# A change to a kernel

A Trainium2 kernel in raw Bass. Each change is traced through the code before it is run; then its result is given, and at the end why.

## The inputs

From the reference program:

~~~python
kernel_name = 'mk_flamingo_gated_d1_seqx_r2_0bf9e9'
~~~

The reference program's inputs, by name, type and shape:

~~~text
x: float32 [16, 256, 1024]
ctx_512: float32 [16, 256, 256]
g_xattn: float32 [1]
g_ffn: float32 [1]
L0_ffn_w_cls: float32 [64, 1024]
L0_ffn_bias: float32 [64]
L0_ffn_w_gate_up: float32 [32, 1024, 1024]
L0_ffn_w_down: float32 [32, 512, 1024]
~~~

## The kernel

This version passes the check below. Parts that the changes do not touch are left out, as marked.

~~~python
from contextlib import ExitStack
import concourse.bass as bass
from concourse import mybir
F32 = mybir.dt.float32
F16 = mybir.dt.float16
I32 = mybir.dt.int32
U32 = mybir.dt.uint32
ALU = mybir.AluOpType
ACT = mybir.ActivationFunctionType
AXX = mybir.AxisListType.X
P = 128
D = 32
G = 4
KV = 8
NH = G * KV
S = 256
T2 = S // P
H = NH * D
KB = H // P
NROUTED = 32
NALL = 64
TOPK = 8
CAP = 512
CT = CAP // P
# ... lines 25 to 29 left out
XS_SCALE = 64.0
C_SCALE = 16.0
W_SCALE = 256.0
A_SCALE = 32.0
# ... lines 34 to 40 stand in the diff
BLOCK_ORDER = (1, 2, 3, 0)
Y_BANK = (4, 0, 2, 4)
FREE = 2
Y_FREE = 8
class Tally:
    def __init__(self, engine, sem, base=0):
        self.engine, self.sem, self.base, self.n = engine, sem, base, 0
    def add(self, instruction):
        instruction.then_inc(self.sem, 1)
        self.n += 1
        return self.base + self.n
    def wait(self, value=None):
        self.engine.wait_ge(self.sem, self.base + self.n if value is None else value)
    def close(self, steps):
        assert self.n == steps, (self.n, steps)
def gated_block_kernel(nc, x, ctx_512, g_xattn, g_ffn, w_cls, bias, w_gate_up, w_down, out, nb=16, ne=NROUTED):
# ... lines 57 to 68 left out
    with ExitStack() as whole:
# ... lines 70 to 72 left out
        def sem(name):
            return whole.enter_context(nc.semaphore(name))
# ... lines 75 to 78 left out
        first = ExitStack()
        stack.append(first)
        x1 = sb("x1", [P, T2, H])
# ... lines 82 to 85 left out
        cx = sb("cx", [P, T2, KV, D])
        kd = sb("kd", [P, T2, KV, 96], F16)
# ... lines 88 to 91 left out
        xn = sb("xn", [P, T2, H])
# ... lines 93 to 98 left out
        x2 = sb("x2", [P, T2, H])
        xs = sb("xs", [P, T2, 2, H], F16)
        xt = sb("xt", [P, 2, T2, KB, P], F16)
        wc = sb("wc", [P, KB, 2, NALL], F16)
        stats = sb("stats", [P, 2, T2, 2, 6])
        mv = sb("mv", [P, 2, T2, 2])
        veps = sb("veps", [P, 2, T2])
        rstd = sb("rstd", [P, 2, T2])
        nmr = sb("nmr", [P, 2, T2])
# ... lines 108 to 119 left out
        token = sb("token", [P, T2, TOPK])
# ... lines 121 to 138 left out
        coef = sb("coef", [P, T2, NROUTED])
        pos = sb("pos", [P, T2, NROUTED])
        place = sb("place", [P, T2, NROUTED])
        carry = sb("carry", [P, NROUTED])
        hot = sb("hot", [P, T2, TOPK, NROUTED])
        pick = sb("pick", [P, 2, T2, TOPK, NROUTED])
        picked = sb("picked", [P, 2, T2 * TOPK])
        dest = sb("dest", [P, 2, T2 * TOPK], I32)
        entry = sb("entry", [P, 2, T2 * TOPK, 2], I32)
# ... lines 148 to 173 left out
        x1_in, cx_in, xr_in = sem("x1_in"), sem("cx_in"), sem("xr_in")
# ... lines 175 to 178 left out
        lists_out = [sem("lists_out0"), sem("lists_out1")]
# ... lines 180 to 189 left out
        pool_order = sem("pool_order")
# ... lines 191 to 199 left out
        khi_ready = sem("khi_ready")
        kd_ready = sem("kd_ready")
        x_full = sem("x_full")
# ... lines 203 to 208 left out
        o_full, o_free = sem("o_full"), sem("o_free")
        x2_ready = sem("x2_ready")
        xhi_ready = sem("xhi_ready")
        xs_ready = sem("xs_ready")
# ... lines 213 to 218 stand in the diff
        gt_full, gt_free = sem("gt_full"), sem("gt_free")
        gu_full = sem("gu_full")
        sg_ready, a32_ready = sem("sg_ready"), sem("a32_ready")
        ahi_ready, alo_ready = sem("ahi_ready"), sem("alo_ready")
        y_full, y_free = sem("y_full"), sem("y_free")
        def on(b, lag):
            return not isinstance(b, int) or 0 <= b + lag < nb
        def at_step(b, n):
            return isinstance(b, int) and b == n
        def fills_of(step):
            lag = {"K": 1, "Q": 2, "M": 1, "X": -2, "L": -2, "C": -2}
# ... lines 230 to 234 left out
        def of_p(b, name):
            return nth_fill(b - 1, name)
# ... lines 237 to 257 left out
        def nth_norm1(b):
            return 2 * b - 2 + (max(0, 3 - b) if isinstance(b, int) else 0)
        def nth_norm2(b):
            return 2 * b + 5 - (max(0, b + 4 - nb) if isinstance(b, int) else 0)
        def loops(eng, step, hinted=None, lead=3):
            for b in range(-2, lead):
                step(b, b % 2)
            trips = (nb - 3 - lead) // 2
            with (nc.Fori(0, trips, engines=[hinted], hint_back_edge=True) if hinted else eng.Fori(0, trips)) as i:
                step(2 * i + lead, 1)
                step(2 * i + lead + 1, 0)
            for b in range(nb - 3, nb + 3):
# ... lines 270 to 275 stand in the diff
            step(0, 0, False)
            with eng.Fori(0, (ne - 4) // 2) as i:
                step(2 * i + 1, 1, False)
# ... lines 279 to 286 left out
        def _(sp):
            sp.dma_start(gates[:, 0:1], g_xattn.rearrange("(a b) -> a b", a=1).to_broadcast([P, 1])).then_inc(small_in, 16)
            sp.dma_start(gates[:, 1:2], g_ffn.rearrange("(a b) -> a b", a=1).to_broadcast([P, 1])).then_inc(small_in, 16)
            sp.dma_start(bias_b[:], bias.rearrange("(a b) -> a b", a=1).to_broadcast([P, NALL])).then_inc(small_in, 16)
# ... lines 291 to 293 left out
            def load_x(b):
                if not is_first(b):
                    sp.wait_ge(xq_ready, 2 * b)
                sp.dma_start(x1[:], x_v[b]).then_inc(x1_in, 16)
            def load_c(b):
                if not is_first(b):
                    sp.wait_ge(kd_ready, b)
                sp.dma_start(cx[:], c_v[b].rearrange("p t (k d) -> p t k d", d=D)).then_inc(cx_in, 16)
            def q_rows(b, par, hf):
                sp.wait_ge(qlo_ready, 4 * b + 2 * hf + 2)
                for c, src in ((0, qh), (1, qh), (2, ql)):
                    for g in range(G):
                        sp.dma_start(qs[32 * c:32 * c + 32, par, head(4 * hf, g):head(4 * hf, g) + 4, :],
                                     src[32 * g:32 * g + 32, hf]).then_inc(q_in[hf], 16)
            def load_v(b, par):
                if not (isinstance(b, int) and b < 2):
                    sp.wait_ge(v_full, 8 * (b - 1))
                for t in range(T2):
                    sp.dma_start(vf[:, par, t, :, 0:D],
                                 c_v[b][:, t].rearrange("p (k d) -> p k d", d=D)).then_inc(v_in, 16)
            def maxima_rows(b, par, hf):
# ... lines 315 to 317 left out
                for part in range(2):
                    sp.dma_start(qs[96 + part:97 + part, par, hs:hs + NH // 2, :],
                                 mrow[16 * part:16 * part + 16, hf, :]).then_inc(mrow_in[hf], 16)
# ... lines 321 to 324 left out
            def store_x2(b):
                sp.wait_ge(x2_ready, b + 1)
                sp.dma_start(o_v[b], x2[:]).then_inc(x2_out, 16)
            def store_pairs(b):
                sp.wait_ge(xs_ready, 2 * b + 2)
                sp.dma_start(pairs_v[b], xs[:].rearrange("p t a h -> p t (a h)")).then_inc(pairs_out, 16)
            def step(b, par):
# ... lines 332 to 351 left out
                if at_step(b, nb - 1):
                    sp.wait_ge(q_in[1], 192 * nb)
                    sp.wait_ge(x_full, of_p(nb - 1, "K1"))
                    for i in range(4):
                        weights(0, i)
                if at_step(b, nb):
                    sp.wait_ge(t_full, 32 * nb)
# ... lines 359 to 381 left out
            for half_out in lists_out:
                sp.wait_ge(half_out, 8 * T2 * TOPK * nb)
            sp.wait_ge(stage1, 4)
            sp.wait_ge(x2_out, 16 * nb)
            sp.wait_ge(pairs_out, 16 * nb)
# ... lines 387 to 410 left out
        def _(pool):
            def const(ins):
                ins.then_inc(pool_order, 1)
                pool_n[0] += 1
                pool.wait_ge(pool_order, pool_n[0])
# ... lines 416 to 440 left out
            n0 = pool_n[0]
            def carry_wait(n):
                pool.wait_ge(pool_order, n0 + n)
                pool.tensor_tensor(spare[:, 2:3], spare[:, 3:4], spare[:, 3:4], ALU.mult).then_inc(pool_order, 1)
            def power(which, n):
                pool.wait_ge(var_ready, n)
                pool.tensor_tensor(rstd[:, which], veps[:, which], half[:], ALU.pow).then_inc(rstd_ready, 1)
            def norm1(b):
                power(0, nth_norm1(b))
            def norm2(b):
                power(1, nth_norm2(b))
            def low_q(b, k):
                taken, n = q_taken(b, f"Q{k}")
                pool.wait_ge(taken, n)
                pool.tensor_tensor(ql[:, k // 2, 2 * (k % 2):2 * (k % 2) + 2], qf[:, k % 2],
# ... lines 456 to 463 stand in the diff
            def scatter(b, par, n0, n1):
                if n0 == 0:
# ... lines 466 to 472 stand in the diff
                        in_=entry[:, par, n, :], in_offset=None, bounds_check=NROUTED * CAP - 1,
# ... lines 474 to 484 stand in the diff
                        norm2(b - 1)
                    if kv == 3 and at_step(b, nb):
# ... lines 487 to 499 stand in the diff
                        low_q(b + 2, 3)
            loops(pool, step, lead=5)
            for half_out in lists_out:
                pool.wait_ge(half_out, 8 * T2 * TOPK * nb)
            pool.memset(slots[:], 0).then_inc(stage1, 1)
            pool.wait_ge(stage1, 4)
            pool.wait_ge(pairs_out, 16 * nb)
            pool.wait_ge(x2_out, 16 * nb)
            pool.wait_ge(xg_clear, 1)
            n0 += carries(nb + 3)
            def gather(e, par):
# ... lines 511 to 513 left out
                carry_wait(e if isinstance(e, int) and e < 2 else (CT + 1) * (e - 2) + 2)
                for c in range(CT):
                    pool.indirect_dma_start(
                        out=xg[:, c].rearrange("p a h -> p (a h)"), out_offset=None, in_=pairs,
                        in_offset=bass.IndirectOffsetOnAxis(ap=gslots[:, par, c, 0:1].bitcast(U32), axis=0),
                        bounds_check=ntok - 1, oob_is_err=False).then_inc(first_in[c] if is_first(e) else gathered, 16)
            def add(e, par, last):
                pool.wait_ge(slots_in[par], 8 * e + 16 if par == 0 else 8 * (e + 1))
                if not is_first(e):
                    pool.wait_ge(added, 16 * CT * e)
                for i, c in enumerate(BLOCK_ORDER):
                    pool.wait_ge(y_free, 8 * e + 2 * (i + 1) + Y_FREE)
                    carry_wait((CT + 1) * e + i + 3 - (max(0, e + 3 - ne) if isinstance(e, int) else 0))
                    pool.indirect_dma_start(
                        out=o_rows, out_offset=bass.IndirectOffsetOnAxis(ap=slots[:, par, c, 0:1].bitcast(U32), axis=0),
                        in_=ys[:, c, :], in_offset=None, bounds_check=ntok - 1, oob_is_err=False,
                        compute_op=ALU.add).then_inc(added, 16)
# ... lines 531 to 539 left out
        def _(act):
            act.wait_ge(small_in, 64)
            act.activation(tgate[:], gates[:], ACT.Tanh).then_inc(setup_act, 1)
            act.activation(wcpair[:, 0, :], wcraw, ACT.Copy, scale=W_SCALE).then_inc(setup_act, 1)
            act.wait_ge(consts, 2)
            def norm_q(b, t):
                if t == 0:
                    act.wait_ge(nmr_ready, nth_norm1(b))
                    if not is_first(b):
# ... lines 549 to 569 stand in the diff
                act.activation(ks[0:96, par, 4 * u:4 * u + 4, :].rearrange("p k s -> p (k s)"), ps_x16[x][0:96, :],
                               ACT.Copy).then_inc(x_free[x], 1)
            def q_stack(b, k):
                act.wait_ge(x_full, of_q(b, f"Q{k}"))
                if k % 2 == 0 and not is_first(b):
                    act.wait_ge(q_in[k // 2], 192 * b)
                if not (is_first(b) and k < 2):
                    act.wait_ge(qlo_ready, 4 * b + k - 1)
                x = x_bank(f"Q{k}", b - 2)
                rows = ps_x[x].rearrange("p (k s) -> p k s", k=2)
                act.activation(qh[:, k // 2, 2 * (k % 2):2 * (k % 2) + 2], rows, ACT.Copy)
                act.activation(qf[:, k % 2], rows, ACT.Copy).then_inc(x_free[x], 1)
            def m_rows(b, hf):
                act.wait_ge(x_full, fill_m(b, hf))
                if not is_first(b):
                    act.wait_ge(mrow_in[hf], 32 * b)
                x = x_bank(f"M{hf}", step_p(b, f"M{hf}"))
                act.activation(mrow[:, hf, :], ps_x16[x][0:32, 0:S], ACT.Copy).then_inc(x_free[x], 1)
            def x_stack(b, u):
                act.wait_ge(x_full, of_r(b, f"X{u}"))
                x = x_bank(f"X{u}", step_r(b, f"X{u}"))
                act.activation(xt[:, u % 2, u // 2].rearrange("p k s -> p (k s)"), ps_x16[x],
                               ACT.Copy).then_inc(x_free[x], 1)
            def router_exp(b):
                act.wait_ge(lneg_ready, b + 1)
                for t in range(T2):
                    act.activation(lexp[:, t], lg[:, t], ACT.Exp, bias=lneg[:, t:t + 1],
                                   scale=1.0 / (XS_SCALE * W_SCALE)).then_inc(lexp_ready, 1)
            def exps(b, kv, tt):
# ... lines 599 to 601 left out
                for pr in range(2):
                    act.wait_ge(t_full, 32 * b + 4 * kv + 2 * tt + pr + 1)
                    act.activation(prob[:, u, 512 * pr:512 * pr + 512], ps_t[:, pr], ACT.Exp,
                                   scale=1.0 / (XS_SCALE * C_SCALE * float(D) ** 0.5)).then_inc(t_free, 1)
            def take_heads(b, kv):
# ... lines 607 to 610 left out
                act.activation(ot[:, kv % 2], ps_v, ACT.Copy).then_inc(v_free, 1)
            def gu_hi(e, j, h):
# ... lines 613 to 616 left out
                act.activation(wgu[:, j % 2, h, 0], wraw[:, j, h * HALF:(h + 1) * HALF], ACT.Copy,
                               scale=W_SCALE).then_inc(wgu_hi, 1)
            def dn_hi(e, n2):
                act.wait_ge(w_in[FB + n2], 32 * (e + 1))
                if not is_first(e):
                    act.wait_ge(y_full, 8 * e)
                act.activation(wdn[:, n2, 0], wraw[:, FB + n2], ACT.Copy, scale=W_SCALE).then_inc(wdn_hi, 1)
            def step(b, par):
                for kv in range(KV):
                    if on(b, 0):
# ... lines 627 to 660 stand in the diff
            act.wait_ge(lexp_ready, 2 * nb)
            act.activation(tgate[:, 0:1], tgate[:, 1:2], ACT.Copy).then_inc(stage1, 1)
            act.wait_ge(stage1, 4)
            act.activation(tgate[:, 0:1], tgate[:, 1:2], ACT.Copy).then_inc(y_free, Y_FREE)
            def silu(e, j):
# ... lines 666 to 668 left out
                act.activation(sg[:, j % 2], ps_gu[:, j % 2, 0], ACT.Silu, scale=1.0 / (XS_SCALE * W_SCALE)).then_inc(sg_ready, 1)
            def act_hi(e, j):
# ... lines 671 to 674 left out
                act.activation(apair[:, 0, j], a32[:, j % 2], ACT.Copy).then_inc(ahi_ready, 1)
            def y_out(e, par, i, n2):
# ... lines 677 to 680 left out
                act.activation(ys[:, c, n2 * 512:(n2 + 1) * 512], psum[:, Y_BANK[i] + n2, :], ACT.Copy,
                               scale=slots[:, par, c, 1:2].bitcast(F32)).then_inc(y_free, 1)
# ... lines 683 to 700 left out
        def _(dve):
            setup = Tally(dve, dve_order)
            def link(ins, tally):
                tally.add(ins)
                tally.wait()
            dve.wait_ge(setup_act, 2)
            dve.tensor_copy(tg_at[:], tgate[:, 0:1]).then_inc(setup_dve, 1)
            dve.tensor_scalar(tg_ff[:], tgate[:, 1:2], ROUTE_SCALE / (A_SCALE * W_SCALE), None, ALU.mult).then_inc(setup_dve, 1)
            dve.scalar_tensor_tensor(out=wcpair[:, 1, :], in0=wcraw, scalar=W_SCALE, in1=wcpair[:, 0, :],
                                     op0=ALU.mult, op1=ALU.subtract).then_inc(setup_dve, 1)
            for u in range(2):
                dve.wait_ge(wc_t, u + 1)
                dve.tensor_copy(wc[:, :, u, :], ps_x16[0][:, 0:KB * NALL].rearrange("p (k e) -> p k e", k=KB)).then_inc(setup_dve, 1)
            dve.wait_ge(consts, 2)
# ... lines 715 to 724 stand in the diff
                    tally.add(dve.bn_aggr(mv[:, which, t], stats[:, which, t]))
                tally.wait()
                scale = XS_SCALE ** -2
                dve.tensor_scalar(veps[:, which], mv[:, which, :, 1], scale, LN_EPS * scale, ALU.mult, ALU.add).then_inc(var_ready, 1)
            def norm_shift(which, n):
# ... lines 730 to 738 stand in the diff
                                         in0=cx[:].rearrange("p t k d -> p (t k) d"), scalar=C_SCALE,
                                         in1=kd[:, :, :, 0:D].rearrange("p t k d -> p (t k) d"),
                                         op0=ALU.mult, op1=ALU.subtract).then_inc(kd_ready, 1)
            def maxima(b, kv, t):
                for pr in range(2):
                    n = 32 * b + 4 * kv + 2 * t + pr
                    dve.wait_ge(s_full, n + 1)
                    if kv % 4 == 0 and t == 0 and pr == 0 and not is_first(b):
# ... lines 747 to 750 left out
            def max_pairs(b, hf, tally):
                dve.wait_ge(s_free, 32 * b + 16 * (hf + 1))
                if not is_first(b):
                    dve.wait_ge(x_full, fill_m(b - 1, hf))
                src = mx[:, :, hf * 16:hf * 16 + 16]
                link(dve.tensor_scalar(mpair[:, hf, :, 0, :], src, -1.0 / M_SCALE, None, ALU.mult), tally)
                dve.scalar_tensor_tensor(out=mpair[:, hf, :, 1, :], in0=src, scalar=-1.0 / M_SCALE,
                                         in1=mpair[:, hf, :, 0, :], op0=ALU.mult, op1=ALU.subtract).then_inc(mpair_ready, 1)
            def heads_out(b, kv, tally):
                dve.wait_ge(o_full, 8 * b + kv + 1)
                link(dve.reciprocal(recip[:], ps_o[:, :, :, D]), tally)
                dve.tensor_tensor(at[:, :, G * kv:G * kv + G, :], ps_o[:, :, :, 0:D],
                                  recip[:].unsqueeze(3).to_broadcast([P, T2, G, D]), ALU.mult).then_inc(o_free, 1)
            def residual(b, tally):
                dve.wait_ge(xr_in, 16 * (b + 1))
                dve.wait_ge(o_free, 8 * (b + 1))
                if not is_first(b):
                    dve.wait_ge(x2_out, 16 * b)
                    dve.wait_ge(xs_ready, 2 * b)
# ... lines 770 to 778 stand in the diff
            def bc(ap, shape):
                return ap.to_broadcast(shape)
            def router_a(b, tally):
                x = x_bank("L", step_r(b, "L"))
                dve.wait_ge(x_full, of_r(b, "L"))
                dve.tensor_reduce(lg[:], ps_x[x][:, 0:2 * T2 * NALL].rearrange("p (t a e) -> p t e a", t=T2, a=2),
                                  AXX, ALU.add).then_inc(x_free[x], 1)
                dve.wait_ge(x_free[x], before("L", step_r(b, "L")) + 1)
                link(dve.tensor_reduce(lmax[:], lg[:], AXX, ALU.max), tally)
                dve.tensor_scalar(lneg[:], lmax[:], -1.0 / (XS_SCALE * W_SCALE), None, ALU.mult).then_inc(lneg_ready, 1)
            def router_b(b, tally):
                dve.wait_ge(lexp_ready, 2 * b + 2)
                link(dve.tensor_reduce(lsum[:], lexp[:], AXX, ALU.add), tally)
                link(dve.reciprocal(lrec[:], lsum[:]), tally)
                link(dve.tensor_tensor(score[:], lexp[:], bc(lrec[:].unsqueeze(2), [P, T2, NALL]), ALU.mult), tally)
                link(dve.tensor_tensor(biased[:], score[:], bc(bias_b[:].unsqueeze(1), [P, T2, NALL]), ALU.add), tally)
# ... lines 795 to 800 stand in the diff
                    tally.add(dve.max_index(topi[:, t], top[:, t], biased[:, t]))
                    tally.add(dve.match_replace(left[:, t], top[:, t], biased[:, t], -1e30))
                tally.wait()
                dve.tensor_tensor(mask[:], left[:], biased[:], ALU.not_equal).then_inc(mask_ready, 1)
                tally.add(dve.tensor_copy(topf[:], topi[:]))
            def router_w(b, tally):
                dve.wait_ge(mask_ready, b + 1)
                tally.wait()
                link(dve.tensor_tensor(wsel[:], score[:], mask[:], ALU.mult), tally)
                tally.add(dve.tensor_reduce(wsum[:, :, 0], wsel[:], AXX, ALU.add))
                tally.add(dve.tensor_reduce(wzero[:, :, 0], wsel[:, :, NROUTED:], AXX, ALU.add))
                tally.add(dve.tensor_tensor(hot[:].rearrange("p t k e -> p (t k) e"),
                                            bc(iota_e[:].unsqueeze(1), [P, T2 * TOPK, NROUTED]),
                                            bc(topf[:].rearrange("p t k -> p (t k)").unsqueeze(2), [P, T2 * TOPK, NROUTED]),
                                            ALU.is_equal))
                tally.wait()
                link(dve.tensor_scalar(wsum[:], wsum[:], ROUTE_EPS, None, ALU.add), tally)
                link(dve.reciprocal(wrec[:], wsum[:]), tally)
                link(dve.tensor_tensor(wzero[:], wzero[:], wrec[:], ALU.mult), tally)
                link(dve.tensor_scalar(wzero[:], wzero[:], ROUTE_SCALE, 1.0, ALU.mult, ALU.add), tally)
                link(dve.scalar_tensor_tensor(out=wfac[:, :, 0], in0=wzero[:, :, 0], scalar=tg_ff[:], in1=wrec[:, :, 0],
                                              op0=ALU.mult, op1=ALU.mult), tally)
                link(dve.tensor_tensor(coef[:], wsel[:, :, 0:NROUTED], bc(wfac[:], [P, T2, NROUTED]), ALU.mult), tally)
            def positions(b, tally):
                x = x_bank("C", step_r(b, "C"))
                dve.wait_ge(x_full, of_r(b, "C"))
# ... lines 827 to 837 stand in the diff
            def entries_b(b, par, tally):
                tally.wait()
                link(dve.tensor_reduce(picked[:], pick[:].rearrange("p w t k e -> p w (t k) e"), AXX, ALU.add), tally)
                if not (isinstance(b, int) and b < 2):
                    dve.wait_ge(lists_out[par], 8 * T2 * TOPK * (b - par))
                tally.add(dve.tensor_scalar(dest[:, par], picked[:, 0], NO_SLOT, None, ALU.add))
                tally.add(dve.tensor_copy(entry[:, par, :, 1].bitcast(F32), picked[:, 1]))
# ... lines 845 to 854 stand in the diff
                return orders(3) + own(3) * (b - 3)
            def gu_lo(e, j, h):
                dve.wait_ge(wgu_hi, 2 * FB * e + 2 * j + h + 1)
                dve.scalar_tensor_tensor(out=wgu[:, j % 2, h, 1], in0=wraw[:, j, h * HALF:(h + 1) * HALF], scalar=W_SCALE,
                                         in1=wgu[:, j % 2, h, 0], op0=ALU.mult, op1=ALU.subtract).then_inc(wgu_lo, 1)
            def dn_lo(e, n2):
                dve.wait_ge(wdn_hi, 2 * e + n2 + 1)
                dve.scalar_tensor_tensor(out=wdn[:, n2, 1], in0=wraw[:, FB + n2], scalar=W_SCALE, in1=wdn[:, n2, 0],
                                         op0=ALU.mult, op1=ALU.subtract).then_inc(wdn_lo, 1)
            def step(b, par):
                tally = Tally(dve, dve_order, orders(b))
                def scored(kv, t):
                    if kv == 0 and on(b, 0):
                        maxima(b, KV - 1, t)
                    if kv > 0 and on(b, 1):
# ... lines 870 to 887 stand in the diff
                    if kv >= 3 and on(b, 0):
# ... lines 889 to 912 stand in the diff
                        dve.wait_ge(v_full, 8 * nb)
                        dve.memset(xg[:], 0.0).then_inc(xg_clear, 1)
                tally.close(own(b))
            loops(dve, step, mybir.EngineType.DVE)
            dve.wait_ge(x_free[x_bank("C", nb + 1)], before("C", nb + 1) + 1)
# ... lines 918 to 922 left out
            def take_t(e, u):
                c, part = u // 2, u % 2
# ... lines 925 to 927 left out
            def gate_up(e, j):
# ... lines 929 to 933 left out
                dve.scalar_tensor_tensor(out=a32[:, j % 2], in0=ps_gu[:, j % 2, 1],
                                         scalar=A_SCALE / (XS_SCALE * W_SCALE), in1=sg[:, j % 2],
                                         op0=ALU.mult, op1=ALU.mult).then_inc(a32_ready, 1)
# ... lines 937 to 959 left out
        def _(pe):
# ... lines 961 to 975 left out
            def k_transpose(b, u):
                pe.wait_ge(kd_ready, b + 1)
                px = take_bank(f"K{u}", b - 1)
                for k in range(4):
                    for t in range(T2):
                        mm = pe.transpose(px[0:96, k * S + t * P:k * S + (t + 1) * P], kd[:, t, 4 * u + k, 0:96], ident[:])
                mm.then_inc(x_full, 1)
            def q_transpose(b, k):
# ... lines 984 to 991 left out
                mm.then_inc(x_full, 1)
            def m_transpose(b, hf):
# ... lines 994 to 997 left out
                mm.then_inc(x_full, 1)
# ... lines 999 to 1047 left out
            def x_transpose(b, u):
# ... lines 1049 to 1053 left out
                mm.then_inc(x_full, 1)
            def logits(b):
# ... lines 1056 to 1065 left out
                mm.then_inc(x_full, 1)
            def counts(b):
# ... lines 1068 to 1076 left out
                pe.matmul(px[:, 2 * n:3 * n], ones[:], m1, start=False, stop=True).then_inc(x_full, 1)
            def step(b, par):
# ... lines 1079 to 1085 left out
                        values(b - 1, 1 - par, kv + KV - 2, u)
                    if kv >= 2 and on(b, 0):
                        values(b, par, kv - 2, u)
                for kv in range(KV):
# ... lines 1090 to 1097 stand in the diff
                    if on(b, 0):
                        scores_t(b, par, kv, 1)
                    scored(kv, 1)
                    if kv < 3 and on(b, -1):
                        o_transpose(b - 1, kv + KV - 3)
                    if kv >= 3 and on(b, 0):
                        o_transpose(b, kv - 3)
                    valued(kv, 1)
                    if kv == 1 and on(b, 0):
# ... lines 1107 to 1112 stand in the diff
                        m_transpose(b + 1, 0)
                    if kv == 6 and on(b, -2):
                        counts(b - 2)
                    if kv == 7 and on(b, 2):
# ... lines 1117 to 1120 left out
            pe.wait_ge(x_free[x_bank("C", nb + 1)], before("C", nb + 1) + 1)
            pe.transpose(ps_x16[1][0:32, 0:P], ident[:, 0:32], ident[:]).then_inc(stage1, 1)
            def t_rows(e, u, skipped=0):
                c, part = u // 2, u % 2
# ... lines 1125 to 1244 left out
~~~

## The check

Each version is built for the chip and then run in the instruction-level simulator with its race detector on. The run must end, and the outputs must be finite and agree with the reference within bounds. A version can fail by a data race, a semaphore race, a deadlock, NaN or inf, wrong values, a read of memory that it has not written, or a refusal by the build. The simulator fills memory that was never written with NaN and refuses most reads of bytes that still belong to an earlier tile. The race detector takes semaphore waits and drains, with what follows from them, as order. Queue order serves between TensorE's matmuls and transposes, except in the row-tile case below; on another engine it does not order a compute instruction's write after an earlier compute instruction's read, whatever the distance. It also counts as data races, when nothing orders them, two engines on one PSUM bank and 32-partition quadrant, reads included; two matmuls from different row tiles of one tiling mode into one bank and quadrant; and two Pool instructions in which different Q7 cores both read or both write the same 16 partitions, the cores being counted from each operand's start partition. A wait on an engine's compute instruction covers its earlier compute instructions. Most reads of SBUF or PSUM bytes last written under another tensor's name are refused, padding included.

## Change 1, to the kernel above

~~~diff
--- before.py
+++ after.py
@@ -34,7 +34,7 @@
 M_SCALE = 32768.0
 VW = 2 * D
 NO_SLOT = float(1 << 20)
-FILLS = ["K0", "X1", "M1", "X2", "X3", "K1", "Q0", "L", "Q1", "M0", "Q2", "C", "Q3", "X0"]
+FILLS = ["K0", "X1", "K1", "M1", "X2", "X3", "Q0", "L", "Q1", "M0", "Q2", "C", "Q3", "X0"]
 Q_SLOT = {3: 0, 4: 1, 6: 2}
 CHUNKS = FB + 2
 HALF = 1024
@@ -213,6 +213,7 @@
         lneg_ready, lexp_ready = sem("lneg_ready"), sem("lexp_ready")
         mask_ready = sem("mask_ready")
         entry_ready = sem("entry_ready")
+        list_ready = sem("list_ready")
         stage1 = sem("stage1")
         wgu_hi, wgu_lo = sem("wgu_hi"), sem("wgu_lo")
         wdn_hi, wdn_lo = sem("wdn_hi"), sem("wdn_lo")
@@ -270,6 +271,8 @@
                 step(b, b % 2)
         def early(b):
             return isinstance(b, int) and b >= nb
+        def on_pool(b):
+            return not (isinstance(b, int) and b >= nb - 3)
         def is_first(b):
             return isinstance(b, int) and b == 0
         def loops2(eng, step):
@@ -456,8 +459,37 @@
                                    qh[:, k // 2, 2 * (k % 2):2 * (k % 2) + 2], ALU.subtract).then_inc(qlo_ready, 1)
             def carries(b):
                 if isinstance(b, int):
-                    return sum(on(i, -3) + (4 * on(i, -3) + 3 * on(i, -4)) * (not early(i)) for i in range(-2, b))
-                return carries(5) + 8 * (b - 5)
+                    return sum(on(i, -3) + (4 * on(i, -3) + 3 * on(i, -4) + N_LIST * on(i, -3)) * (not early(i))
+                               for i in range(-2, b))
+                return carries(5) + (8 + N_LIST) * (b - 5)
+            N_LIST = 12
+            def lists_of(b, par, part):
+                first = carries(b + 3) + (3 if on(b, -1) else 0) - (0 if part == 2 or not on(b, -1) else 2 - part)
+                n = [n0 + first + (0, 2, 7)[part]]
+                def link(ins):
+                    ins.then_inc(pool_order, 1)
+                    n[0] += 1
+                    pool.wait_ge(pool_order, n[0])
+                sums = pick[:].rearrange("p w t k e -> p (w t k) e")
+                picked_t = picked[:].rearrange("p w n -> p (w n)").unsqueeze(2)
+                if part == 0:
+                    pool.wait_ge(list_ready, b + 1)
+                    for w, src in ((0, place), (1, coef)):
+                        link(pool.tensor_tensor(pick[:, w], hot[:], src[:].unsqueeze(2).to_broadcast([P, T2, TOPK, NROUTED]),
+                                                ALU.mult))
+                elif part == 1:
+                    for half_e in (16, 8, 4, 2):
+                        link(pool.tensor_tensor(sums[:, :, 0:half_e], sums[:, :, 0:half_e], sums[:, :, half_e:2 * half_e], ALU.add))
+                    link(pool.tensor_tensor(picked_t, sums[:, :, 0:1], sums[:, :, 1:2], ALU.add))
+                else:
+                    if not (isinstance(b, int) and b < 2):
+                        pool.wait_ge(lists_out[par], 8 * T2 * TOPK * (b - par))
+                    carry_wait(n[0] - n0)
+                    pool.tensor_scalar(dest[:, par], picked[:, 0], NO_SLOT, None, ALU.add).then_inc(pool_order, 1)
+                    pool.tensor_copy(entry[:, par, :, 1].bitcast(F32), picked[:, 1]).then_inc(pool_order, 1)
+                    pool.tensor_copy(entry[:, par, :, 0], token[:].rearrange("p t k -> p (t k)")).then_inc(pool_order, 1)
+                    carry_wait(n[0] - n0 + 4)
+                    pool.tensor_scalar(token[:], token[:], float(S), None, ALU.add).then_inc(entry_ready, 1)
             def paced(b, kv, n):
                 pool.wait_ge(v_full, 8 * b + kv - 2)
                 carry_wait(carries(b) + n)
@@ -466,7 +498,7 @@
                     if is_first(b):
                         pool.wait_ge(lists_set, 16)
                     pool.wait_ge(entry_ready, b + 1)
-                    carry_wait(carries(b + 3) + 3 * (on(b, -1) and not early(b + 3 if isinstance(b, int) else b)))
+                    carry_wait(carries(b + 3) + (3 * on(b, -1) + N_LIST) * on_pool(b))
                 for n in range(n0, min(n1, T2 * TOPK)):
                     pool.indirect_dma_start(
                         out=lists, out_offset=bass.IndirectOffsetOnAxis(ap=dest[:, par, n:n + 1].bitcast(U32), axis=0),
@@ -474,11 +506,17 @@
                         oob_is_err=False).then_inc(lists_out[par], 16)
             def step(b, par):
                 for kv in range(KV):
-                    if kv == 0 and on(b, 2):
+                    if kv < 3 and on(b, -4) and not early(b):
+                        if kv == 1 and on(b, 2):
+                            norm1(b + 2)
+                        paced(b, kv, kv + (0, 0, 3)[kv] + (0, 0, 0)[kv])
+                        scatter(b - 4, par, 10 + 2 * kv, 12 + 2 * kv)
+                    elif kv == 1 and on(b, 2):
                         norm1(b + 2)
-                    if kv < 3 and on(b, -4) and not early(b):
-                        paced(b, kv, kv)
-                        scatter(b - 4, par, 10 + 2 * kv, 12 + 2 * kv)
+                    if on(b, -3) and not early(b) and kv in (1, 2, 3):
+                        lists_of(b - 3, 1 - par, kv - 1)
+                    if kv == 4 and on(b, -1) and not early(b):
+                        norm2(b - 1)
                     if kv == 2 and at_step(b, nb):
                         scatter(b - 3, 1 - par, 0, 10)
                     if kv == 3 and on(b, -1) and early(b):
@@ -487,13 +525,11 @@
                         scatter(b - 3, 1 - par, 10, T2 * TOPK)
                     elif kv >= 3 and on(b, -3) and not at_step(b, nb):
                         if kv > 3 and not early(b):
-                            paced(b, kv, kv if on(b, -4) else kv - 3)
+                            paced(b, kv, kv + N_LIST if on(b, -4) else kv - 3 + N_LIST)
                         if at_step(b, nb - 1) or early(b):
                             scatter(b - 3, 1 - par, 3 * kv - 9, 3 * kv - 6 if kv < KV - 1 else T2 * TOPK)
                         else:
                             scatter(b - 3, 1 - par, 2 * kv - 6, 2 * kv - 4)
-                    if kv == 3 and on(b, -1) and not early(b):
-                        norm2(b - 1)
                     if kv in Q_SLOT and on(b, 2):
                         low_q(b + 2, Q_SLOT[kv])
                     if kv == 7 and on(b, 2):
@@ -549,21 +585,21 @@
                         act.wait_ge(x_full, of_q(b - 1, "Q3"))
                 act.activation(xq[:, t], x1[:, t], ACT.Identity, scale=rstd[:, 0, t:t + 1],
                                bias=nmr[:, 0, t:t + 1]).then_inc(xq_ready, 1)
-            def hi_k(b):
-                act.wait_ge(cx_in, 16 * (b + 1))
-                if not is_first(b):
-                    act.wait_ge(x_full, of_p(b - 1, "K1"))
-                for c in (0, 2):
-                    act.activation(kd[:, :, :, c * D:(c + 1) * D], cx[:], ACT.Copy, scale=C_SCALE).then_inc(khi_ready, 1)
-            def hi_x(b, t):
-                if t == 0:
+            def hi_k(b, c):
+                if c == 0:
+                    act.wait_ge(cx_in, 16 * (b + 1))
+                    if not is_first(b):
+                        act.wait_ge(x_full, of_p(b - 1, "K1"))
+                act.activation(kd[:, :, :, c * D:(c + 1) * D], cx[:], ACT.Copy, scale=C_SCALE).then_inc(khi_ready, 1)
+            def hi_x(b, t, c):
+                if t == 0 and c == 0:
                     act.wait_ge(nmr_ready, nth_norm2(b))
                     if not is_first(b):
                         act.wait_ge(x_full, of_r(b - 1, "X3"))
                         act.wait_ge(pairs_out, 16 * b)
-                for to in (xs[:, t, 0, :], xn[:, t]):
-                    act.activation(to, x2[:, t], ACT.Identity, scale=rstd[:, 1, t:t + 1],
-                                   bias=nmr[:, 1, t:t + 1]).then_inc(xhi_ready, 1)
+                to = xn[:, t] if c else xs[:, t, 0, :]
+                act.activation(to, x2[:, t], ACT.Identity, scale=rstd[:, 1, t:t + 1],
+                               bias=nmr[:, 1, t:t + 1]).then_inc(xhi_ready, 1)
             def k_stack(b, par, u):
                 act.wait_ge(x_full, of_p(b, f"K{u}"))
                 x = x_bank(f"K{u}", b - 1)
@@ -627,34 +663,49 @@
                         exps(b, kv, 0)
                     if kv == 0 and on(b, -2):
                         x_stack(b - 2, 0)
-                    if kv in (0, 3) and on(b, 1):
-                        k_stack(b + 1, 1 - par, kv // 3)
-                    if kv in Q_SLOT and on(b, 2):
-                        q_stack(b + 2, Q_SLOT[kv])
+                    if kv in (0, 1) and on(b, 1):
+                        k_stack(b + 1, 1 - par, kv)
+                    if kv == 2 and on(b, 2):
+                        norm_q(b + 2, 0)
+                    if kv == 3 and on(b, -2):
+                        x_stack(b - 2, 3)
+                    if kv == 4 and on(b, 2):
+                        hi_k(b + 2, 0)
+                        q_stack(b + 2, 1)
                     if kv == 5 and on(b, -1):
-                        hi_x(b - 1, 0)
+                        hi_x(b - 1, 0, 0)
+                    if kv == 5 and on(b, 2):
+                        hi_k(b + 2, 2)
+                    if kv == 6 and on(b, 1):
+                        m_rows(b + 1, 0)
+                    if kv == 6 and on(b, 2):
+                        q_stack(b + 2, 2)
+                    if kv == 7 and on(b, -1):
+                        hi_x(b - 1, 1, 1)
                     if on(b, 0):
                         exps(b, kv, 1)
                     if kv < 2 and on(b, -1):
                         take_heads(b - 1, kv + KV - 2)
                     if kv >= 2 and on(b, 0):
                         take_heads(b, kv - 2)
+                    if kv == 0 and on(b, -2):
+                        x_stack(b - 2, 1)
+                    if kv == 1 and on(b, 0):
+                        m_rows(b, 1)
+                    if kv == 1 and on(b, -2):
+                        x_stack(b - 2, 2)
+                    if kv == 2 and on(b, 2):
+                        norm_q(b + 2, 1)
+                    if kv == 3 and on(b, 2):
+                        q_stack(b + 2, 0)
+                    if kv == 4 and on(b, -2):
+                        router_exp(b - 2)
+                    if kv == 5 and on(b, -1):
+                        hi_x(b - 1, 0, 1)
+                    if kv == 6 and on(b, -1):
+                        hi_x(b - 1, 1, 0)
                     if kv == 7 and on(b, 2):
                         q_stack(b + 2, 3)
-                    if kv in (1, 2) and on(b, 2):
-                        norm_q(b + 2, kv - 1)
-                    if kv == 1 and on(b, 0):
-                        m_rows(b, 1)
-                    if kv < 3 and on(b, -2):
-                        x_stack(b - 2, kv + 1)
-                    if kv == 4 and on(b, -2):
-                        router_exp(b - 2)
-                    if kv == 5 and on(b, 1):
-                        m_rows(b + 1, 0)
-                    if kv == 5 and on(b, -1):
-                        hi_x(b - 1, 1)
-                    if kv == 3 and on(b, 2):
-                        hi_k(b + 2)
                     if kv >= 4 and at_step(b, nb + 2):
                         gu_hi(0, (kv - 4) // 2, kv % 2)
             loops(act, step, mybir.EngineType.Activation)
@@ -715,10 +766,10 @@
             dve.wait_ge(setup_dve, 5)
             def carry_wait(tally):
                 tally.add(dve.memset(spare[:, 0:1], 0.0))
-            def norm_stats(src, which, tally):
-                for t in range(T2):
-                    for c in range(2):
-                        tally.add(dve.bn_stats(stats[:, which, t, c], src[:, t, 512 * c:512 * c + 512]))
+            def norm_stats(src, which, t, tally):
+                for c in range(2):
+                    tally.add(dve.bn_stats(stats[:, which, t, c], src[:, t, 512 * c:512 * c + 512]))
+            def norm_var(which, tally):
                 tally.wait()
                 carry_wait(tally)
                 for t in range(T2):
@@ -730,9 +781,9 @@
                 dve.wait_ge(rstd_ready, n)
                 dve.scalar_tensor_tensor(out=nmr[:, which], in0=mv[:, which, :, 0], scalar=-1.0, in1=rstd[:, which],
                                          op0=ALU.mult, op1=ALU.mult).then_inc(nmr_ready, 1)
-            def stats_q(b, tally):
+            def stats_q(b, t, tally):
                 dve.wait_ge(x1_in, 16 * (b + 1))
-                norm_stats(x1, 0, tally)
+                norm_stats(x1, 0, t, tally)
             def low_k(b):
                 dve.wait_ge(khi_ready, 2 * b + 2)
                 dve.scalar_tensor_tensor(out=kd[:, :, :, D:2 * D].rearrange("p t k d -> p (t k) d"),
@@ -770,9 +821,9 @@
                 dve.scalar_tensor_tensor(out=x2[:].rearrange("p t h -> p (t h)"), in0=at[:].rearrange("p t h d -> p (t h d)"),
                                          scalar=tg_at[:], in1=xr[:].rearrange("p t h -> p (t h)"),
                                          op0=ALU.mult, op1=ALU.add).then_inc(x2_ready, 1)
-            def stats_x(b, tally):
+            def stats_x(b, t, tally):
                 dve.wait_ge(x2_ready, b + 1)
-                norm_stats(x2, 1, tally)
+                norm_stats(x2, 1, t, tally)
             def low_x(b, t):
                 dve.wait_ge(xhi_ready, 4 * b + 2 * t + 2)
                 dve.tensor_tensor(xs[:, t, 1], xn[:, t], xs[:, t, 0], ALU.subtract).then_inc(xs_ready, 1)
@@ -795,6 +846,10 @@
                 carry_wait(tally)
                 for t in range(T2):
                     tally.add(dve.max(top[:, t], biased[:, t]))
+                tally.wait()
+            def router_i(b, tally):
+                if not is_first(b):
+                    dve.wait_ge(entry_ready, b)
                 tally.wait()
                 carry_wait(tally)
                 for t in range(T2):
@@ -827,11 +882,16 @@
                 px = ps_x[x][:, 0:3 * NROUTED].rearrange("p (t e) -> p t e", t=3)
                 link(dve.tensor_tensor(pos[:], px[:, 0:2], bc(carry[:].unsqueeze(1), [P, T2, NROUTED]), ALU.add), tally)
                 dve.tensor_tensor(carry[:], px[:, 2], carry[:], ALU.add).then_inc(x_free[x], 1)
-            def entries_a(b, tally):
                 tally.wait()
                 link(dve.tensor_tensor(place[:], pos[:], bc(slot0[:].unsqueeze(1), [P, T2, NROUTED]), ALU.add), tally)
-                link(dve.scalar_tensor_tensor(out=place[:], in0=pos[:], scalar=float(CAP), in1=place[:],
-                                              op0=ALU.is_lt, op1=ALU.mult), tally)
+                dve.scalar_tensor_tensor(out=place[:], in0=pos[:], scalar=float(CAP), in1=place[:],
+                                         op0=ALU.is_lt, op1=ALU.mult).then_inc(list_ready, 1)
+            def entries_a(b, tally):
+                dve.wait_ge(list_ready, b + 1)
+                if not on_pool(b - 1):
+                    tally.wait()
+                else:
+                    dve.wait_ge(entry_ready, b)
                 for w, src in ((0, place), (1, coef)):
                     for t in range(T2):
                         tally.add(dve.tensor_tensor(pick[:, w, t], hot[:, t], bc(src[:, t].unsqueeze(1), [P, TOPK, NROUTED]), ALU.mult))
@@ -845,10 +905,10 @@
                 link(dve.tensor_copy(entry[:, par, :, 0], token[:].rearrange("p t k -> p (t k)")), tally)
                 dve.tensor_scalar(token[:], token[:], float(S), None, ALU.add).then_inc(entry_ready, 1)
                 dve.wait_ge(entry_ready, b + 1)
-            N_A, N_PAIRS, N_OUT, N_R1, N_R2, N_R3 = 7, 1, 1, 7, 25, 10
+            N_A, N_PAIRS, N_OUT, N_R1, N_R2, N_R3 = 7, 1, 1, 7, 26, 8
             def own(b):
                 return (N_A * on(b, 2) + N_PAIRS * (on(b, 0) + on(b, 1)) + N_OUT * (3 * on(b, -1) + 5 * on(b, 0))
-                        + N_R1 * on(b, -1) + N_R2 * on(b, -2) + N_R3 * on(b, -3))
+                        + N_R1 * on(b, -1) + N_R2 * on(b, -2) + N_R3 * (on(b, -3) and early(b)))
             def orders(b):
                 if isinstance(b, int):
                     return sum(own(i) for i in range(-2, b))
@@ -870,18 +930,24 @@
                         maxima(b + 1, kv - 1, t)
                 for kv in range(KV):
                     scored(kv, 0)
-                    if kv == 0 and on(b, 2):
-                        stats_q(b + 2, tally)
+                    if kv == 0 and early(b) and on(b, -3):
+                        entries_a(b - 3, tally)
+                        entries_b(b - 3, 1 - par, tally)
+                    if kv < 2 and on(b, 2):
+                        stats_q(b + 2, kv, tally)
                     if kv == 1 and on(b, 2):
-                        norm_shift(0, nth_norm1(b + 2))
-                    if kv == (0 if early(b) else 1) and on(b, -3):
-                        entries_a(b - 3, tally)
+                        norm_var(0, tally)
                     if kv == 3 and on(b, -1):
-                        stats_x(b - 1, tally)
+                        stats_x(b - 1, 0, tally)
                     if kv == 4 and on(b, -1):
-                        norm_shift(1, nth_norm2(b - 1))
-                    if kv == 6 and on(b, -1):
-                        low_x(b - 1, 0)
+                        norm_var(1, tally)
+                    if kv == 4 and on(b, -2):
+                        router_a(b - 2, tally)
+                    if kv == 6 and on(b, -2):
+                        router_i(b - 2, tally)
+                    if kv == 7 and on(b, -2):
+                        router_w(b - 2, tally)
+                        positions(b - 2, tally)
                     scored(kv, 1)
                     if kv < 3 and on(b, -1):
                         heads_out(b - 1, kv + KV - 3, tally)
@@ -889,24 +955,22 @@
                         heads_out(b, kv - 3, tally)
                     if kv == 0 and on(b, 0):
                         max_pairs(b, 1, tally)
-                    if kv == (0 if early(b) else 2) and on(b, -3):
-                        entries_b(b - 3, 1 - par, tally)
+                    if kv == 1 and on(b, 2):
+                        norm_shift(0, nth_norm1(b + 2))
                     if kv == 2 and on(b, -1):
                         residual(b - 1, tally)
-                    if kv == 3 and on(b, -2):
-                        router_a(b - 2, tally)
+                    if kv == 3 and on(b, -1):
+                        stats_x(b - 1, 1, tally)
                     if kv == 4 and on(b, 1):
                         max_pairs(b + 1, 0, tally)
-                    if kv == 4 and on(b, 2):
+                    if kv == 4 and on(b, -1):
+                        norm_shift(1, nth_norm2(b - 1))
+                    if kv == 5 and on(b, 2):
                         low_k(b + 2)
                     if kv == 5 and on(b, -2):
                         router_b(b - 2, tally)
-                    if kv == 6 and on(b, -1):
-                        low_x(b - 1, 1)
-                    if kv == 6 and on(b, -2):
-                        positions(b - 2, tally)
-                    if kv == 7 and on(b, -2):
-                        router_w(b - 2, tally)
+                    if kv >= 6 and on(b, -1):
+                        low_x(b - 1, kv - 6)
                     if kv >= 4 and at_step(b, nb + 2):
                         gu_lo(0, (kv - 4) // 2, kv % 2)
                     if kv == 0 and at_step(b, nb + 1):
@@ -1090,8 +1154,8 @@
                     if on(b, 0):
                         scores_t(b, par, kv, 0)
                     scored(kv, 0)
-                    if kv in (0, 3) and on(b, 1):
-                        k_transpose(b + 1, kv // 3)
+                    if kv == 0 and on(b, 1):
+                        k_transpose(b + 1, 0)
                     if kv in Q_SLOT and on(b, 2):
                         q_transpose(b + 2, Q_SLOT[kv])
                     valued(kv, 0)
@@ -1107,6 +1171,8 @@
                         m_transpose(b, 1)
                     if kv in (0, 1, 2) and on(b, -2):
                         x_transpose(b - 2, kv + 1)
+                    if kv == 0 and on(b, 1):
+                        k_transpose(b + 1, 1)
                     if kv == 3 and on(b, -2):
                         logits(b - 2)
                     if kv == 5 and on(b, 1):
~~~

### Trace

1. Hunks in order.
 - `FILLS`: K1 moves ahead of M1 in the shared PSUM banks.
 - New semaphore `list_ready` and new helper `on_pool(b)`.
 - Pool: `carries` gains `N_LIST = 12`, and `lists_of` builds `pick`, `picked`, `dest`, `entry` and `token` in three parts. The count in `scatter`, the `paced` offsets and the places of `norm1` and `norm2` change.
 - ACT: `hi_k` and `hi_x` are split by pass, and the step order is rearranged.
 - DVE: statistics split by `t`, `router_i` split out, `place` moved into `positions` with `list_ready`, entries kept for late blocks only, N_R2 = 26, N_R3 = 8, step order rearranged.
 - PE: `k_transpose(b+1, 1)` moves from kv 3 to kv 0.

2. FILLS against issue order. PE at kv 0 issues K0, then X1, then K1. At kv 1 come M1 and X2, at kv 2 X3, at kv 3 Q0 and L, at kv 4 Q1, at kv 5 M0. ACT drains K0, X1, K1, M1, X2, X3, Q0, Q1, M0, Q2 in that order (`k_stack(b + 1, 1 - par, kv)` at kv 0 and 1, `x_stack(b - 2, 3)` at kv 3 before `q_stack(b + 2, 0)`). DVE takes L at kv 4. The orders agree. The bodies of `take_bank` and `x_bank` are left out.

3. DVE tally, since `tally.close(own(b))` would refuse the build.
 - Router group: `router_a` 1; `router_b` 4 links, a carry and 2 maxima, 7; `router_i` a carry, 4 and `topf`, 6; `router_w` 1+3+4+2 = 10; `positions` 2. The sum is 26, equal to N_R2.
 - The old N_R3 of 10 was 2 place links, 4 products and 4 in `entries_b`. Without the place links it is 8.
 - Norm group: 4 bn_stats, a carry and 2 bn_aggr, 7.
 All three match.

4. Legality of the Pool operands. All are SBUF, fp32 or int32, over 128 partitions from partition 0. The broadcast `src[:].unsqueeze(2).to_broadcast([P, T2, TOPK, NROUTED])` has three free dims, as `recip` in `heads_out` has. The halving adds write elements 0 to half_e in place over the same elements of in0, while in1 is disjoint. `hot`, `place` and `coef` are written by DVE before `list_ready` is incremented. The Trainium skill's GPSIMD page bars PSUM from Pool, and none is used. No fault.

5. Handshake between DVE and Pool. Can DVE overwrite `hot` or `coef` while Pool reads them? `router_i(b)` waits `entry_ready` ≥ b, which Pool raises for block b−1 at step b+2, kv 3. DVE waits at step b+2, kv 6, before `router_w` overwrites. Pool's part 0 for block b waits `list_ready` ≥ b+1, raised at step b+2, kv 7, and is issued at step b+3. That closes without a cycle.

6. Pool's own counter `pool_order`. Increments per step: `paced` makes one at each of kv 0..2 when `on(b, -4)`, `lists_of` makes 2 (part 0), 5 (part 1) and 5 (part 2: a carry, three writes, a carry), `scatter` with n0 = 0 makes one, and `paced` at kv 4..7 makes four. A middle step makes 3+12+1+4 = 20, equal to `(8 + N_LIST)`. The step totals are right; the offsets inside a step need the same walk.

7. First trip, step 3 (block 0). `on(3, -4)` is false, so kv 0..2 have no `paced`. `carries(3)` = 0. Part 0 raises 1 and 2 with waits 1 and 2; part 1 reaches 7; part 2 waits 7, raises 8 to 11, waits 11 and raises 12. `scatter` waits 0+12 and makes 13. `paced` at kv 4 waits 4−3+12 = 13, and by kv 7 the count is 17. `carries(4)` = 1+4+12 = 17. Consistent (all relative to n0).

8. Step 4 (block 1), the first with `on(b, -4)`.
 - kv 0: `paced(b, 0, 0)` waits 17 and raises 18.
 - kv 1: `paced(b, 1, 1)` waits 18 and raises 19. Then part 0 starts. `first` is 17 + 3 − 2 = 18, though 19 increments have been issued. Its links raise 20 and 21 but wait only for 19 and 20. Both write different halves of `pick`, so this shortfall alone does no damage here.
 - kv 2: `paced(b, kv, kv + (0, 0, 3)[kv] + (0, 0, 0)[kv])` gives n = 2+3 = 5, so `carry_wait(17 + 5)` waits for 22.
 The question is whether 22 can be reached.

9. Increments issued by then in step 4: two by `paced` and two by part 0, so 17+4 = 21. The 22nd increment is the memory-free multiply inside this very `carry_wait`, which stands after its own `pool.wait_ge(pool_order, n0 + n)`. Part 1 comes later on the same queue. Could another source raise it? In the printed code, only Pool's `const`, `carry_wait` and `link` increment `pool_order`; DVE's tallies use `dve_order`. `n0 = pool_n[0]` counts exactly the setup increments. So Pool stops at step 4, kv 2.

10. Could a larger nb or a later step avoid it? `loops(pool, step, lead=5)` issues step 4 as a Python integer, and with nb = 16 neither `early(4)` nor a missing `on(4, -4)` skips it. Every run reaches the wait.

11. What the stop does to the others: Pool no longer issues `low_q` or `norm2`, so SP's `q_rows` and DVE's `norm_shift`, then PE and ACT starve. The run cannot end.

12. Does a race come earlier? Part 1 at step 4 would read `pick` with `first` one short, waiting 22 after its first link when 23 is needed, which could leave dependent adds unordered. It lies behind the blocked wait and never issues. In step 3 each link's count is exact. On ACT, `hi_x` writes xs t0 and xn t0 before `low_x(b, 0)` waits `4 * b + 2 * t + 2`, and t1 likewise, so the split is ordered. `hi_k` c = 0 and c = 2 both precede `low_k`, which waits `2 * b + 2`. The statistics of `t` = 0 and 1 are joined by `tally.wait()` in `norm_var`. No earlier fault is seen.

13. Forecast: the build's counts close, and the first four blocks' work starts correctly. Then Pool waits at step 4, kv 2 for a count of 22 when only 21 can have been made. This is certain on every schedule and comes before the under-waited links of part 1. The run should hang.

Verdict before the run: it deadlocks (chance of passing: 3 in 100).

### Result

The version deadlocked.

~~~text
DeadlockException: Deadlock detected!
simulate(): machine quiescent with 11 timeline(s) still parked — deadlock:
  Core 0: PL waits for an instruction of its own.
  The program has branches, so an instruction said to be still to come may never run.
  Core 0: PL is stuck at I-1029 (TensorTensor, kernel.py:447): pool_order (Sem132) is 35 and must be >= 36. PL I-1029 (TensorTensor, kernel.py:447) would add 1, but PL is stuck at it; 148 more instructions would add to it.
  Core 0: DVE is stuck at I-5571 (TensorScalarPtr, kernel.py:782): rstd_ready (Sem137) is 10 and must be >= 11. PL I-1066 (TensorTensor, kernel.py:450) would add 1, but comes 24 instructions after I-1029, where PL is stuck; 9 more instructions would add to it.
  Core 0: SP is stuck at I-413 (DMACopy, kernel.py:309): qlo_ready (Sem142) is 24 and must be >= 26. PL I-1064 (TensorTensor, kernel.py:458) would add 1, but comes 23 instructions after I-1029, where PL is stuck; 15 more instructions would add to it.
  Core 0: PE is stuck at I-9228 (Matmult, kernel.py:1074): s_free (Sem149) is 176 and must be >= 177. DVE I-4947 (TensorReduce, kernel.py:800) adds 1 on each pass of its l
~~~

## Trying a fix

Trace steps 8 and 9 found the fault. Pool's I-1029 is `carry_wait`'s multiply: `pool_order` 35 against 36 is 21 against 22 above an inferred `n0` of 14. The wait needs 21, and `first` needs 2 in part 0 and 3 in part 1.

~~~diff
--- before.py
+++ after.py
@@ -465,5 +465,5 @@
             N_LIST = 12
             def lists_of(b, par, part):
-                first = carries(b + 3) + (3 if on(b, -1) else 0) - (0 if part == 2 or not on(b, -1) else 2 - part)
+                first = carries(b + 3) + (3 if on(b, -1) else 0) - (1 if part == 0 and on(b, -1) else 0)
                 n = [n0 + first + (0, 2, 7)[part]]
                 def link(ins):
@@ -510,5 +510,5 @@
                         if kv == 1 and on(b, 2):
                             norm1(b + 2)
-                        paced(b, kv, kv + (0, 0, 3)[kv] + (0, 0, 0)[kv])
+                        paced(b, kv, kv + (0, 0, 2)[kv])
                         scatter(b - 4, par, 10 + 2 * kv, 12 + 2 * kv)
                     elif kv == 1 and on(b, 2):
~~~

In step 4, part 0 now waits 20 and 21, `paced` at kv 2 waits 21 and raises 22, and part 1 waits 23 to 27. Part 2 and `scatter` already fit, and the step still makes 20 increments. Every wait then asks for exactly what has been issued. The risk is a fault that the stop hid in the rearranged DVE, ACT and PE order or in the late steps; the printed handshakes close. Chance of passing: 77 in 100.

The patched version passed the check.

The pass confirms that Pool gets through step 4 and all later steps, and that the rearranged DVE, ACT and PE order holds in the simulator; the patched version was not run on a chip. The patch cures the fault by matching waits to increments already issued, and gives up none of the change. The hunk that corrects `paced` was not tested alone, so the race that the short counts of `first` would leave is not proven.

## Why change 1 failed

The deciding rule comes from the code's arithmetic: Pool runs its queue in order, so a wait on its own `pool_order` may count only increments that stand before it in that queue. Before the change, `kv` 0 to 2 of every step before `nb` held no `pool_order` increments but those of `paced`, and the plain offset `kv` was exact. A chip would hang too: the Trainium skill's page on debugging hangs names unsatisfiable semaphore waits as a cause.

The trace in hindsight. Steps 8 and 9 decided it. Step 9 calls the multiply in `carry_wait` memory-free, which is false, since it reads and writes columns of `spare`; the count does not depend on it. Also false is step 9's "only Pool's `const`, `carry_wait` and `link` increment `pool_order`" omits the three direct `.then_inc(pool_order, 1)` writes in part 2, which step 6 had counted. Step 3's three are already within the 17 and step 4's come later on Pool's queue, so the conclusion stands. Step 12's second fault, part 1 one count short, recounts correctly: 22 awaited, 23 needed. The patched version does not have it, since its first link there waits for 23. Step 2 rested on the left-out bodies of `take_bank` and `x_bank`; the patched version keeps those changes and passes the check.

To carry over. When increments of an engine's own semaphore are inserted between waits on absolute counts, walk the queue through the first step where all contributors are active; a correct total per step does not show that offsets within it are reachable.
